# A change to a kernel

A Trainium2 kernel in raw Bass for eight cores. Each change is traced through the code before it is run; then its result is given, and at the end why.

## The inputs

From the reference program:

~~~python
kernel_name = 'mk_xattn_ffn_d2_seqx_r8_f94c9b'
~~~

The reference program's inputs, by name, type and shape, before any split over the cores:

~~~text
x: float32 [128, 64, 128]
ctx_1024: float32 [128, 64, 128]
L0_xattn_Wq: float32 [128, 512]
L0_xattn_Wk: float32 [128, 512]
L0_xattn_Wv: float32 [128, 512]
L0_xattn_Wo: float32 [512, 128]
L0_xattn_bo: float32 [128]
L0_ffn_scale: float32 [128]
L0_ffn_gate_w: float32 [16, 128]
L0_ffn_gate_b: float32 [16]
L0_ffn_mlp1_w: float32 [16, 256, 128]
L0_ffn_mlp1_b: float32 [16, 256]
L0_ffn_mlp2_w: float32 [16, 128, 128]
L0_ffn_mlp2_b: float32 [16, 128]
L1_xattn_Wq: float32 [128, 128]
L1_xattn_Wk: float32 [128, 128]
L1_xattn_Wv: float32 [128, 128]
L1_xattn_Wo: float32 [128, 128]
L1_xattn_bo: float32 [128]
L1_ffn_choice: float32 [8, 128]
L1_ffn_W1: float32 [8, 128, 512]
L1_ffn_W2: float32 [8, 512, 128]
~~~

## The kernel

This version passes the check below. Parts that the changes do not touch are left out, as marked.

~~~python
from contextlib import ExitStack
import concourse.bass as bass
from concourse import mybir
F32 = mybir.dt.float32
F32R = mybir.dt.float32r
U32 = mybir.dt.uint32
I32 = mybir.dt.int32
ALU = mybir.AluOpType
ACT = mybir.ActivationFunctionType
AX = mybir.AxisListType
CORES = 8
TILES = 2
P = 128
D = 128
SEQ = 64
TILE = 512
SUBS = TILE // P
ROWS = TILE // SEQ
H0, DH0 = 8, 64
H1, DH1 = 16, 8
HB = H1 // 2
E0, K0 = 16, 4
E1, K1, F1 = 8, 2, 512
C1 = F1 // P
BIASED = 3
BLOCKS = (TILE * K1 - P) // P + E1
SLOTS = BLOCKS * P
PER_EXPERT = TILE // P
GROUP = 4
GROUPS = -(-BLOCKS // GROUP)
RING = 6
EPS = 1e-5
ALPHA, LIMIT = 1.702, 7.0
LOW = -3.0e38
PACK = {}
# ... lines 36 to 39 left out
PACK_WIDTH = sum(w for _, w in PACK.values())
ROW_WIDTH = 2 * D + E0
def first_keys(t):
    steps = [("ctx_split", 0), ("combine", 0), ("combine", 1)] if t == 0 else []
    steps += [("ln_stats", 1), ("k0", 0), ("k0", 1), ("ln_apply", 1)]
    for j in range(2, H0):
        steps += [("k0", j)]
        if j == 3:
            steps += [("T", 1)]
        if (j, t) == (5, 0):
            steps += [("w10", 0)]
        if j >= 4:
            steps += [("v0", j - 4)]
    return steps
def first_scores(t):
    steps = []
    for j in range(SUBS + 3):
        if j < SUBS:
            steps += [("S0", j), ("exp0", j), ("v0", 4 + j)]
        if 0 <= j - 1 < SUBS:
            steps += [("norm0", j - 1)]
        if 0 <= j - 2 < SUBS:
            steps += [("PT0", j - 2)]
        if 0 <= j - 3 < SUBS:
            steps += [("PV0", j - 3)]
    return steps
def first_routes(t):
    late = [("w20", 0)] if t == 0 else []
    steps = [("res0", 0), ("ln_stats", 2)] + late + [("ln_apply", 2), ("T", 2), ("gate", 0), ("route_a", 0),
                                                     ("route_b", 0), ("route_c", 0)]
    return steps
def first_experts():
    steps = []
    for e in range(E0 + 3):
        if 0 <= e - 3:
            steps += [("acc0", e - 3)]
        if e - 3 == BIASED - 1:
            steps += [("rT", 0)]
        if e < E0:
            steps += [("h0", e)]
        if 0 <= e - 1 < E0:
            steps += [("s0", e - 1)]
        if 0 <= e - 2 < E0:
            steps += [("y0", e - 2)]
        if e - 3 == BIASED - 1:
            steps += [("rb", 0)]
    return steps
def second_keys():
    return [("k1", 0), ("v1", 0), ("v1", 1)]
def second_scores():
    steps = [("ln_stats", 3), ("ln_apply", 3), ("T", 3), ("q1", 0)]
    for j in range(SUBS + 3):
        if j < SUBS:
            steps += [("S1", j), ("exp1", j)]
        if 0 <= j - 1 < SUBS:
            steps += [("norm1", j - 1)]
        if 0 <= j - 2 < SUBS:
            steps += [("PT1", j - 2)]
        if 0 <= j - 3 < SUBS:
            steps += [("PV1", j - 3)]
    return steps
def second_routes():
    return [("oT", 0), ("wo", 0), ("res1", 0), ("ln_stats", 4), ("ln_apply", 4), ("T", 4), ("gate", 1),
            ("route_a", 1), ("route_b", 1), ("rank", 0), ("place", 0), ("scatter", 0), ("route_c", 1), ("share", 0)]
def second_experts():
    steps = [("fetch", b) for b in range(RING)] + [("turn", 0)]
    for b in range(BLOCKS + 2):
        if b < BLOCKS:
            steps += [("h1", b)]
        if 0 <= b - 1 < BLOCKS:
            steps += [("s1", b - 1)]
        if 0 <= b - 2:
            steps += [("y1", b - 2)]
            if b - 2 + RING < BLOCKS:
                steps += [("fetch", b - 2 + RING)]
            if (b - 2) % GROUP == GROUP - 1 or b - 2 == BLOCKS - 1:
                steps += [("put", (b - 2) // GROUP)]
        if b % GROUP == 1 and b // GROUP + 1 < GROUPS:
            steps += [("turn", b // GROUP + 1)]
    return steps + [("get", s) for s in range(SUBS)] + [("acc1", s) for s in range(SUBS)] + [("store", 0)]
def of(t, steps):
    return [(name, j, t) for name, j in steps]
def braid(x, y):
    out, n = [], 0
    for i, step in enumerate(x):
        out.append(step)
        upto = n if step[0] == "gate" else len(y) * (i + 1) // len(x)
        out += y[n:upto]
        n = upto
    return out
ATTENTION = (of(0, first_keys(0)) + of(1, [("ctx_split", 0)]) + of(0, first_scores(0))
# ... lines 131 to 134 left out
EXPERTS = [step for experts in (first_experts(), second_experts()) for t in range(TILES) for step in of(t, experts)]
BEHIND = "00000000000000000000000000000000000000000000000000000022200000000904340051100030014310000031000055300823143040324232020060311027002040000000100010100130001042322360452240143024026600"
def woven():
    steps, left = [], list(EXPERTS)
    for step, digit in zip(ATTENTION, BEHIND):
        n = int(digit, 36)
        steps += [step] + left[:n]
        left = left[n:]
    return steps + left
SCHEDULE = woven()
TURNS = [s for s in first_experts() if s[0] in ("h0", "y0")]
BLOCK_TURNS = [s for s in second_experts() if s[0] in ("turn", "h1")]
def last_of_group(b):
    return min(b - b % GROUP + GROUP, BLOCKS) - 1
def banks_of(name, j, t=0):
    if (name, j) in TURNS:
        return [5 + TURNS.index((name, j)) % 3]
    if name in ("rT", "rb"):
        return banks_of("y0", BIASED - 1)
    if name == "k0":
        return [j % 2]
    if name == "v0":
        return [2 + j % 2]
    if name == "v1":
        return [2 + j]
    if name in ("k1", "q1", "gate", "rank", "oT"):
        return [0]
    if name == "wo":
        return [1]
    if name == "T":
        return [4]
    if name == "S0":
        return [j % 2]
    if name == "PT0":
        return [2 + j % 2]
    if name == "S1":
        return [0, 1]
    if name == "PT1":
        return [2, 3]
    if name in ("PV0", "PV1"):
        return [4] if j == SUBS - 1 else []
    if name in ("turn", "h1"):
        n = BLOCK_TURNS.index((name, j))
        return [(5, 6, 3)[n % 3]] if t else [5 + n % 2]
    if name == "y1":
        return [(7, 2)[j // GROUP % 2] if t else 7] if j == last_of_group(j) else []
    return []
USES = {b: [s for s in SCHEDULE if b in banks_of(*s)] for b in range(8)}
def use(bank, name, j, t):
    return USES[bank].index((name, j, t)) + 1
ROUTE_STEPS = 8
def build_program(nc, x, ctxT, qk0, vo0, pack, rows, b20, w10T, w20T, w11, w21, out):
    with ExitStack() as ctx:
        def sb(name, shape, dt=F32):
            return ctx.enter_context(nc.sbuf_tensor(name, shape, dt))
        def sem(name):
            return ctx.enter_context(nc.semaphore(name))
        def per_tile(name, shape, dt=F32):
            return [sb(f"{name}_{t}", shape, dt) for t in range(TILES)]
        def sems(name):
            return [sem(f"{name}_{t}") for t in range(TILES)]
        A_hi = sb("A_hi", [P, H0, D], F32R)
        A_lo = sb("A_lo", [P, H0, D], F32R)
# ... lines 198 to 205 left out
        def weight(name):
            at, width = PACK[name]
            return packed[:, at:at + width]
# ... lines 209 to 212 left out
        ident = sb("ident", [P, P])
        minus_half = sb("minus_half", [P, 2, SUBS])
        ones = sb("ones", [P, P])
        earlier = sb("earlier", [P, P])
        zeros = sb("zeros", [P, D])
        above = sb("above", [P, PER_EXPERT])
        before = sb("before", [P, E1, E1 * PER_EXPERT])
        block_at = sb("block_at", [P, BLOCKS])
        row_at = sb("row_at", [P, 1])
        band = sb("band", [P, HB])
        bands = sb("bands", [P, H1])
        ctx_t = per_tile("ctx_t", [P, TILE])
        x_in = per_tile("x_in", [P, SUBS, D])
        x1 = per_tile("x1", [P, SUBS, D])
        x3 = per_tile("x3", [P, SUBS, D])
        acc = x_in
        z = per_tile("z", [P, SUBS, D])
        zT = per_tile("zT", [P, TILE])
        st = per_tile("st", [P, SUBS, 6])
        mv = per_tile("mv", [P, SUBS, 2])
        vv = per_tile("vv", [P, 2, SUBS])
        rs = per_tile("rs", [P, 2, SUBS])
# ... lines 235 to 253 left out
        over = per_tile("over", [P, E1, PER_EXPERT])
        summed = per_tile("summed", [P, E1, E1 * PER_EXPERT])
        base = per_tile("base", [P, E1])
        pos = per_tile("pos", [P, SUBS, E1])
        p8 = per_tile("p8", [P, SUBS, 8])
        slot = per_tile("slot", [P, SUBS * K1], U32)
        passed = per_tile("passed", [P, BLOCKS, E1 - 1])
        owner = per_tile("owner", [P, BLOCKS])
# ... lines 262 to 268 left out
        tz = sb("tz", [P, SUBS, D])
# ... lines 270 to 275 left out
        xT0 = sb("xT0", [P, SLOTS])
# ... lines 277 to 281 left out
        g0, s0, th1, s1 = work[:, 0:3, :], work[:, 3:6, :], work[:, 6:8, :], work[:, 8:12, :]
        raw10 = work[:, 0:4, :]
        kp_flat = kp[:, :, :].rearrange("p h n -> p (h n)")
        half = H0 * D
        a_flat = [a[:, :, :].rearrange("p h d -> p (h d)").bitcast(F32) for a in (A_hi, A_lo)]
        xb = [[a_flat[P * b // half][:, P * b % half:P * b % half + P] for b in range(BLOCKS)],
              [kp_flat[:, P * b:P * b + P] for b in range(BLOCKS)]]
        xb_group = [[a_flat[TILE * g // half][:, TILE * g % half:TILE * g % half + TILE] for g in range(GROUPS)],
                    [kp_flat[:, TILE * g:TILE * g + TILE] for g in range(GROUPS)]]
        xT = [xT0[:, :], kp_flat[:, SLOTS:2 * SLOTS]]
        y_rows = xT
        picked = [v[:, 0:SUBS * K1 * D] for v in xT]
        slots_in = [nc.dram_tensor(f"slots_in_{t}", [SLOTS, D], F32, kind="Internal").ap() for t in range(TILES)]
        w12 = nc.dram_tensor("w12", [P * E1, 2 * F1], F32, kind="Internal").ap()
        slots_out = [nc.dram_tensor(f"slots_out_{t}", [SLOTS, D], F32, kind="Internal").ap() for t in range(TILES)]
        ps01 = ctx.enter_context(nc.psum_tensor("ps01", [P, 2, TILE], F32))
        ps23 = ctx.enter_context(nc.psum_tensor("ps23", [P, 2, TILE], F32))
        ps4 = ctx.enter_context(nc.psum_tensor("ps4", [P, TILE], F32))
        ps56 = ctx.enter_context(nc.psum_tensor("ps56", [P, 2, TILE], F32))
        ps7 = ctx.enter_context(nc.psum_tensor("ps7", [P, TILE], F32))
        BANK = [ps01[:, 0, :], ps01[:, 1, :], ps23[:, 0, :], ps23[:, 1, :], ps4[:, :],
                ps56[:, 0, :], ps56[:, 1, :], ps7[:, :]]
        full = [sem(f"full{b}") for b in range(8)]
        free = [sem(f"free{b}") for b in range(8)]
        loaded = {n: sem(f"loaded_{n}") for n in ("qk0", "vo0", "pack", "rows", "b20", "w10", "w20")}
        x_loaded, ctx_loaded, stored = sems("x_loaded"), sems("ctx_loaded"), sem("stored")
        pool_drained = sem("pool_drained")
        waited_apart = sem("waited_apart")
        consts = sem("consts")
        prep_products = sem("prep_products")
# ... lines 312 to 315 left out
        zeroed = sem("zeroed")
# ... lines 317 to 321 left out
        scattered = sems("scattered")
        block_loaded = [[sem(f"block_loaded_{t}_{g}") for g in range(GROUPS)] for t in range(TILES)]
        fetched = [sem(f"fetched_{i}") for i in range(RING)]
        y1_done = sem("y1_done")
        share_step = sems("share_step")
        put_done = sems("put_done")
        get_done = [[sem(f"get_done_{t}_{s}") for s in range(SUBS)] for t in range(TILES)]
        acc_step = sems("acc_step")
        banding = sem("banding")
        bn_done = sems("bn_done")
        var_ready = sems("var_ready")
        rstd_ready = sems("rstd_ready")
        z_ready = sems("z_ready")
        z2_ready = sems("z2_ready")
# ... lines 336 to 351 left out
        th1_ready = sems("th1_ready")
        def wait_full(eng, b, name, j, t):
            eng.wait_ge(full[b], use(b, name, j, t))
        def wait_emptied(eng, b, name, j, t):
            eng.wait_ge(free[b], use(b, name, j, t))
        def wait_free(eng, b, name, j, t):
            if use(b, name, j, t) > 1:
                eng.wait_ge(free[b], use(b, name, j, t) - 1)
        def wait_y1_done(eng, n):
            t, j = n // BLOCKS, n % BLOCKS
            if j == last_of_group(j):
                wait_full(eng, banks_of("y1", j, t)[0], "y1", j, t)
            else:
                eng.wait_ge(y1_done, (BLOCKS - GROUPS) * t + j - j // GROUP + 1)
        def wait_apart(eng, s, value):
            eng.wait_ge(s, value)
            eng.sem_inc(waited_apart, 1)
        def probabilities(eng, j, t):
            e = ex0[:, j, :].rearrange("p (h m) -> p h m", h=H0)
            eng.wait_ge(inv_done[t], j + 1)
            eng.tensor_tensor(e, e, ri[t][:, j, :].unsqueeze(2).to_broadcast([P, H0, SEQ]),
                              ALU.mult).then_inc(prob_ready[t], 1)
        block = ctx.enter_context(nc.Block())
        @block.sync
        def _(sp):
            sp.dma_start(ex[:, 0, :], qk0).then_inc(loaded["qk0"], 16)
            sp.dma_start(ctx_t[0][:, :], ctxT[0]).then_inc(ctx_loaded[0], 16)
            sp.dma_start(x_in[0][:, :, :], x[0]).then_inc(x_loaded[0], 16)
            sp.dma_start(pt[:, 0, :], vo0).then_inc(loaded["vo0"], 16)
            sp.dma_start(rows_b[:, :], rows.broadcast_to([P, ROW_WIDTH])).then_inc(loaded["rows"], 16)
            sp.dma_start(raw10, w10T).then_inc(loaded["w10"], 16)
            sp.dma_start(ctx_t[1][:, :], ctxT[1]).then_inc(ctx_loaded[1], 16)
            sp.dma_start(x_in[1][:, :, :], x[1]).then_inc(x_loaded[1], 16)
            sp.dma_start(packed[:, :], pack).then_inc(loaded["pack"], 16)
            sp.dma_start(b2r[:, :], b20).then_inc(loaded["b20"], 16)
            sp.dma_start(w20[:, :, :], w20T).then_inc(loaded["w20"], 16)
            sp.dma_start(w12[:, 0:F1], w11.rearrange("p e f -> (p e) f")).then_inc(joined, 16)
            sp.dma_start(w12[:, F1:2 * F1].rearrange("(p e) n -> p e n", e=E1),
                         w21.rearrange("p (e c) d -> p e (c d)", c=C1)).then_inc(joined, 16)
            sp.wait_ge(consts, 1)
            for t in range(TILES):
                sp.dma_start(slots_in[t].rearrange("(b p) d -> p b d", p=P),
                             zeros[:, :].unsqueeze(1).to_broadcast([P, BLOCKS, D])).then_inc(zeroed, 16)
            for name, j, t in SCHEDULE:
                if name == "scatter":
                    sp.wait_ge(scattered[t], 16 * SUBS * K1)
                    for g in range(GROUPS):
                        n = min(GROUP, BLOCKS - GROUP * g)
                        rows_in = slots_in[t][TILE * g:TILE * g + P * n, :].rearrange("(b p) d -> p b d", p=P)
                        sp.dma_start(xb_group[t][g][:, 0:P * n].rearrange("p (b d) -> p b d", d=D),
                                     rows_in).then_inc(block_loaded[t][g], 16)
                elif name == "put":
                    b = min(GROUP * j + GROUP, BLOCKS) - 1
                    wait_emptied(sp, banks_of("y1", b, t)[0], "y1", b, t)
                    rows_out = slots_out[t][TILE * j:P * b + P, :].rearrange("(b p) d -> p b d", p=P)
                    sp.dma_start(rows_out, y_rows[t][:, TILE * j:P * b + P].rearrange("p (b d) -> p b d", d=D)
                                 ).then_inc(put_done[t], 16)
                elif name == "store":
                    sp.wait_ge(acc_step[t], SUBS * K1)
                    sp.dma_start(out[t], acc[t][:, :, :]).then_inc(stored, 16)
            sp.wait_ge(stored, 16 * TILES)
        @block.tensor
        def _(pe):
            def mm3(dst, l_hi, l_lo, r_hi, r_lo):
                pe.matmul(dst, l_hi, r_lo, start=True, stop=False)
                pe.matmul(dst, l_lo, r_hi, start=False, stop=False)
                return pe.matmul(dst, l_hi, r_hi, start=False, stop=True)
            for name, j, t in SCHEDULE:
# ... lines 420 to 431 left out
                elif name == "k0":
# ... lines 433 to 436 left out
                    wait_free(pe, b, name, j, t)
                    mm3(BANK[b], A_hi[:, j, :], A_lo[:, j, :], op_hi[:, :], op_lo[:, :]).then_inc(full[b], 1)
                elif name == "v0":
                    if j == 0:
# ... lines 441 to 445 left out
                    pe.matmul(BANK[b][0:SEQ, :], seq, Cw[:, 0, :, :], start=True, stop=True)
                    pe.matmul(BANK[b][SEQ:P, :], seq, Cw[:, 1, :, :], start=True, stop=True).then_inc(full[b], 1)
                elif name == "k1":
                    if t == 0:
                        pe.wait_ge(loaded["pack"], 16)
                    wait_free(pe, 0, name, j, t)
                    pe.matmul(BANK[0], wk1, ctx_t[t][:, :], start=True, stop=True).then_inc(full[0], 1)
                elif name == "T":
                    if t == 0 and j == 1:
                        pe.wait_ge(consts, 1)
                    pe.wait_ge(z_ready[t], j)
                    wait_free(pe, b, name, j, t)
                    src = tz if j == 2 else z[t]
                    for s in range(SUBS):
                        mm = pe.transpose(BANK[b][:, P * s:P * s + P], src[:, s, :], ident[:, :])
                    mm.then_inc(full[b], 1)
                elif name == "S0":
                    if j == 0:
                        wait_emptied(pe, 4, "T", 1, t)
                        wait_emptied(pe, 1, "k0", H0 - 1, t)
                    wait_free(pe, b, name, j, t)
                    for r in range(2):
# ... lines 468 to 477 left out
                elif name == "PV0":
                    wait_emptied(pe, 2 + j % 2, "PT0", j, t)
                    if j == 0:
                        wait_emptied(pe, banks_of("v0", ROWS - 1)[0], "v0", ROWS - 1, t)
                        wait_free(pe, 4, name, SUBS - 1, t)
                    for i in range(H0 // 2):
# ... lines 484 to 607 left out
                elif name == "turn":
                    pe.wait_ge(block_loaded[t][j], 16)
                    wait_free(pe, b, name, j, t)
                    for i in range(min(GROUP, BLOCKS - GROUP * j)):
                        mm = pe.transpose(BANK[b][:, P * i:P * i + P], xb[t][GROUP * j + i], ident[:, :])
                    mm.then_inc(full[b], 1)
                elif name == "h1":
                    if j % GROUP == 0:
                        wait_emptied(pe, banks_of("turn", j // GROUP, t)[0], "turn", j // GROUP, t)
                    n = BLOCKS * t + j
                    pe.wait_ge(fetched[n % RING], 16 * (n // RING + 1))
# ... lines 619 to 621 left out
                                       xT[t][:, P * j:P * j + P], start=True, stop=True, skip_group_check=True)
                    mm.then_inc(full[b], 1)
                elif name == "y1":
                    hb, last = banks_of("h1", j, t)[0], last_of_group(j)
                    yb = banks_of(name, last, t)[0]
                    wait_emptied(pe, hb, "h1", j, t)
                    if j % GROUP == 0:
                        wait_free(pe, yb, name, last, t)
                    n = BLOCKS * t + j
                    for c in range(C1):
                        mm = pe.matmul(BANK[yb][:, P * (j % GROUP):P * (j % GROUP) + P],
                                       s1[:, j % 4, P * c:P * c + P], w12_at[:, n % RING, F1 + D * c:F1 + D * c + D],
                                       start=(c == 0), stop=(c == C1 - 1), skip_group_check=True)
                    mm.then_inc(full[yb] if j == last else y1_done, 1)
        @block.scalar
        def _(act):
            def copy_out(b, dst, name, j, t, **how):
                wait_full(act, b, name, j, t)
                act.activation(dst, BANK[b], ACT.Copy, **how).then_inc(free[b], 1)
            for name, j, t in SCHEDULE:
                banks = banks_of(name, j, t)
# ... lines 643 to 702 left out
                elif name == "h0":
                    wait_emptied(act, b, name, j, t)
                    if j >= 3:
                        wait_full(act, banks_of("y0", j - 3)[0], "y0", j - 3, t)
                    act.activation(s0[:, j % 3, :], g0[:, j % 3, :], ACT.Tanh,
                                   scale=ALPHA / 2).then_inc(tanh_done[t], 1)
# ... lines 709 to 716 left out
                elif name == "h1":
                    if j >= 2:
                        wait_emptied(act, banks_of(name, j - 2, t)[0], name, j - 2, t)
                    wait_full(act, b, name, j, t)
                    act.activation(th1[:, j % 2, :], BANK[b], ACT.Tanh, scale=0.5).then_inc(th1_ready[t], 1)
# ... lines 722 to 725 left out
        def _(dve):
            def row_max(b, name, j, t):
                wait_full(dve, b, name, j, t)
                m = mx[t][:, j % 2, HB * b:HB * b + HB] if name == "S1" else mx0[t][:, j, :]
                dve.tensor_reduce(m, BANK[b].rearrange("p (h m) -> p h m", h=8), AX.X, ALU.max,
                                  negate=True).then_inc(max_done[t], 1)
            def layer_norm(dst, src, kind, t):
                for s in range(SUBS):
                    ins = dve.tensor_scalar(dst[:, s, :], src[:, s, :], mv[t][:, s, 0:1], rs[t][:, kind, s:s + 1],
                                            ALU.subtract, ALU.mult)
                return ins
            def part_wv1():
                dve.wait_ge(loaded["pack"], 16)
                for r in range(2):
                    pairs = wv1[:, r, :].rearrange("p (i r d) -> p i r d", r=2, d=DH1)
                    ins = dve.memset(pairs[:, :, 1 - r, :], 0.0)
                ins.then_inc(prep_v, 1)
            def mark_bands():
                dve.wait_ge(consts, 1)
                dve.tensor_reduce(bands[:, :], ident[:, :].rearrange("p (h d) -> p h d", d=DH1), AX.X,
                                  ALU.add).then_inc(banding, 1)
                dve.wait_ge(banding, 1)
                dve.tensor_tensor(band[:, :], bands[:, 0:HB], bands[:, HB:H1], ALU.add).then_inc(banding, 1)
            for name, j, t in SCHEDULE:
                banks = banks_of(name, j, t)
# ... lines 751 to 757 left out
                elif name == "v0":
                    wait_full(dve, b, name, j, t)
                    dve.tensor_copy(vp[:, j, :], BANK[b]).then_inc(free[b], 1)
                elif name == "ln_stats":
                    src = x_in[t] if j == 1 else x1[t] if j < 4 else x3[t]
# ... lines 763 to 766 left out
                    elif j == 3:
                        wait_emptied(dve, banks_of("y0", E0 - 1)[0], "y0", E0 - 1, t)
                    else:
                        wait_emptied(dve, 1, "wo", 0, t)
                    for s in range(SUBS):
                        ins = dve.bn_stats(st[t][:, s, :], src[:, s, :])
                    ins.then_inc(bn_done[t], 1)
                    wait_apart(dve, bn_done[t], 2 * j - 1)
                    for s in range(SUBS):
                        ins = dve.bn_aggr(mv[t][:, s, :], st[t][:, s, :])
                    ins.then_inc(bn_done[t], 1)
                    dve.wait_ge(bn_done[t], 2 * j)
                    var = mv[t][:, :, 1]
                    ins = dve.tensor_scalar(vv[t][:, 0, :], var, EPS, None, ALU.add)
                    if j == 2:
                        ins = dve.tensor_scalar(vv[t][:, 1, :], var, 1.0 + EPS, EPS * EPS, ALU.mult, ALU.add)
                    ins.then_inc(var_ready[t], 1)
                elif name == "ln_apply":
                    src = x_in[t] if j == 1 else x1[t] if j < 4 else x3[t]
                    if j == 2:
                        dve.wait_ge(rstd_ready[t], j)
                        layer_norm(tz, src, 1, t).then_inc(z_ready[t], 1)
                    dve.wait_ge(rstd_ready[t], j)
                    if j == 3:
                        dve.wait_ge(x1z_ready[t], 1)
                    layer_norm(z[t], src, 0, t).then_inc(z2_ready[t] if j == 2 else z_ready[t], 1)
                elif name == "ctx_split":
                    dve.wait_ge(ctx_hi_done[t], 1)
                    dve.tensor_tensor(op_lo[:, :], ctx_t[t][:, :], op_hi[:, :].bitcast(F32),
# ... lines 796 to 802 left out
                elif name == "exp1":
# ... lines 804 to 806 left out
                    dve.tensor_tensor(ex1[j % 3][:, TILE:2 * TILE].rearrange("p (h m) -> p h m", h=HB),
                                      BANK[1].rearrange("p (h m) -> p h m", h=HB),
                                      mx[t][:, j % 2, HB:H1].unsqueeze(2).to_broadcast([P, HB, SEQ]),
                                      ALU.add).then_inc(free[1], 1)
                elif name == "norm0":
                    wait_emptied(dve, j % 2, "S0", j, t)
# ... lines 813 to 815 left out
                elif name == "norm1":
                    dve.wait_ge(exp_done[t], j + 1)
                    dve.tensor_reduce(sm[t][:, j % 2, :], ex1[j % 3].rearrange("p (h m) -> p h m", h=H1),
                                      AX.X, ALU.add).then_inc(sum_done[t], 1)
                    dve.wait_ge(sum_done[t], j + 1)
                    dve.reciprocal(ri1[t][:, j, :], sm[t][:, j % 2, :]).then_inc(inv_done[t], 1)
# ... lines 822 to 926 left out
                elif name == "place":
# ... lines 928 to 957 left out
                    dve.wait_ge(place_step[t], 6)
                    dve.tensor_reduce(owner[t][:, :], passed[t][:, :, :], AX.X, ALU.add).then_inc(place_step[t], 1)
                    dve.wait_ge(place_step[t], 7)
                    dve.tensor_scalar(rows_at[t][:, :], owner[t][:, :], row_at[:, 0:1], None,
                                      ALU.add).then_inc(owner_ready[t], 1)
                elif name == "share":
                    wide = [P, K1, SUBS, E1]
# ... lines 965 to 969 left out
                    dve.scalar_tensor_tensor(out=mine[t][:, :, :, :], in0=mine[t][:, :, :, :], scalar=0.5,
                                             in1=r1[t][:, :, :].unsqueeze(1).to_broadcast(wide), op0=ALU.mult,
                                             op1=ALU.mult).then_inc(share_step[t], 1)
                    dve.wait_ge(share_step[t], 2)
                    dve.tensor_reduce(share[t][:, :, :], mine[t][:, :, :, :], AX.X,
                                      ALU.add).then_inc(share_step[t], 1)
                elif name == "turn":
                    wait_full(dve, b, name, j, t)
                    n = P * min(GROUP, BLOCKS - GROUP * j)
                    dve.tensor_copy(xT[t][:, TILE * j:TILE * j + n], BANK[b][:, 0:n]).then_inc(free[b], 1)
                elif name == "put":
                    last = min(GROUP * j + GROUP, BLOCKS) - 1
                    yb = banks_of("y1", last, t)[0]
                    wait_full(dve, yb, "y1", last, t)
                    n = P * (last + 1 - GROUP * j)
                    dve.tensor_copy(y_rows[t][:, TILE * j:TILE * j + n], BANK[yb][:, 0:n]).then_inc(free[yb], 1)
                elif name == "acc1":
                    dve.wait_ge(get_done[t][j], 16 * K1)
                    if j == 0:
                        dve.wait_ge(share_step[t], 3)
                    for k in range(K1):
                        if k:
                            dve.wait_ge(acc_step[t], K1 * j + k)
                        at = D * (K1 * j + k)
                        dve.scalar_tensor_tensor(out=acc[t][:, j, :], in0=picked[t][:, at:at + D],
                                                 scalar=share[t][:, k, j:j + 1], in1=(acc if k else x3)[t][:, j, :],
                                                 op0=ALU.mult, op1=ALU.add).then_inc(acc_step[t], 1)
                elif t == 0 and (name, j) == ("PV0", SUBS - 1):
                    mark_bands()
                    part_wv1()
        @block.gpsimd
        def _(pool):
            pool.memset(ident[:, :], 0.0)
            pool.memset(minus_half[:, :, :], -0.5)
            pool.memset(ones[:, :], 1.0)
            pool.memset(earlier[:, :], 1.0)
            pool.memset(zeros[:, :], 0.0)
            pool.memset(before[:, :, :], float(P))
            for t in range(TILES):
                for gl, mt, n, k in ((gl0[t], mt0[t], E0, K0), (gl1[t], mt1[t], E1, K1)):
# ... lines 1010 to 1019 left out
            pool.iota(above[:, :], pattern=[[P, PER_EXPERT]], base=0, channel_multiplier=0,
                      allow_small_or_imprecise_dtypes=True)
            pool.iota(block_at[:, :], pattern=[[P, BLOCKS]], base=0, channel_multiplier=0,
                      allow_small_or_imprecise_dtypes=True)
            pool.iota(row_at[:, :], pattern=[[0, 1]], base=0, channel_multiplier=E1,
                      allow_small_or_imprecise_dtypes=True)
            pool.drain().then_inc(consts, 1)
            for name, j, t in SCHEDULE:
                if name == "ln_stats":
# ... lines 1029 to 1032 left out
                    if j in (1, 3):
# ... lines 1034 to 1036 left out
                        pool.tensor_tensor(dst[:, :, :], src[:, :, :], bo.unsqueeze(1).to_broadcast([P, SUBS, D]),
                                           ALU.add).then_inc(bias_added[t], 1)
                elif name == "w10":
                    pool.wait_ge(w10_hi_done, 1)
                    pool.tensor_tensor(w10_lo[:, :, :], raw10.rearrange("p a (b i) -> p (a b) i", i=P),
                                       w10_hi[:, :, :].bitcast(F32), ALU.subtract).then_inc(w10_split, 1)
                elif name == "scatter":
                    if t == 0:
                        pool.wait_ge(zeroed, 16 * TILES)
                    pool.wait_ge(z_ready[t], 4)
                    pool.wait_ge(slot_ready[t], 1)
                    for s in range(SUBS):
                        for k in range(K1):
                            at = slot[t][:, K1 * s + k:K1 * s + k + 1]
                            pool.indirect_dma_start(out=slots_in[t], out_offset=bass.IndirectOffsetOnAxis(ap=at, axis=0),
                                                    in_=z[t][:, s, :], in_offset=None).then_inc(scattered[t], 16)
                elif name == "fetch":
                    n = BLOCKS * t + j
                    if j == 0:
# ... lines 1056 to 1060 left out
                    pool.indirect_dma_start(out=w12_at[:, n % RING, :], out_offset=None, in_=w12,
                                            in_offset=bass.IndirectOffsetOnAxis(ap=rows_at[t][:, j:j + 1], axis=0)
                                            ).then_inc(fetched[n % RING], 16)
                elif name == "get":
                    if j == 0:
                        pool.wait_ge(put_done[t], 16 * GROUPS)
                    for k in range(K1):
                        at = slot[t][:, K1 * j + k:K1 * j + k + 1]
                        to = D * (K1 * j + k)
                        pool.indirect_dma_start(out=picked[t][:, to:to + D], out_offset=None, in_=slots_out[t],
                                                in_offset=bass.IndirectOffsetOnAxis(ap=at, axis=0)
                                                ).then_inc(get_done[t][j], 16)
                elif name == "norm0" and t == 1:
                    probabilities(pool, j, t)
                elif name == "ln_apply" and j == 2:
                    pool.wait_ge(z2_ready[t], 1)
                    pool.tensor_tensor(x1[t][:, :, :], x1[t][:, :, :], z[t][:, :, :],
                                       ALU.add).then_inc(x1z_ready[t], 1)
                elif name == "s0":
                    pool.wait_ge(th0_ready[t], j + 1)
                    pool.tensor_tensor(s0[:, j % 3, :], s0[:, j % 3, :], g0[:, j % 3, :],
                                       ALU.mult).then_inc(s0_ready[t], 1)
def kernel(**inputs):
    import numpy as _np
    from concourse.bass_utils import run_bass_kernel_spmd as _run
    v = {k: _np.asarray(a) for k, a in inputs.items()}
    B, S, Dm = v["x"].shape
    T = B * S // TILE
    def in_halves(w):
        return w.reshape(2, H0 // 2, DH0, Dm).transpose(0, 2, 1, 3).reshape(2 * DH0, H0 // 2 * Dm)
    def by_parity(w):
        return w.reshape(H0 // 2, 2, DH0, Dm).transpose(1, 2, 0, 3).reshape(2 * DH0, H0 // 2 * Dm)
# ... lines 1093 to 1113 left out
    args = {name: nc.dram_tensor(name, a.shape, mybir.dt.from_np(a.dtype), kind="ExternalInput").ap()
            for name, a in maps[0].items()}
    out = nc.dram_tensor("out", [per_core, P, SUBS, Dm], F32, kind="ExternalOutput").ap()
# ... lines 1117 to 1120 left out
~~~

## The check

Each version is built for the chip and then run in the instruction-level simulator with its race detector on. The run must end, and the outputs must be finite and agree with the reference within bounds. A version can fail by a data race, a semaphore race, a deadlock, NaN or inf, wrong values, a read of memory that it has not written, or a refusal by the build. The simulator fills memory that was never written with NaN and refuses most reads of bytes that still belong to an earlier tile.

## Change 1, to the kernel above

~~~diff
--- before.py
+++ after.py
@@ -29,6 +29,9 @@
 GROUP = 4
 GROUPS = -(-BLOCKS // GROUP)
 RING = 6
+PARTS = [(GROUP * g, min(GROUP, BLOCKS - GROUP * g)) for g in range(GROUPS - 1)]
+PARTS += [(GROUP * (GROUPS - 1), BLOCKS - GROUP * (GROUPS - 1) - 1), (BLOCKS - 1, 1)]
+SPARE = TILE * K1
 EPS = 1e-5
 ALPHA, LIMIT = 1.702, 7.0
 LOW = -3.0e38
@@ -112,11 +115,15 @@
             steps += [("y1", b - 2)]
             if b - 2 + RING < BLOCKS:
                 steps += [("fetch", b - 2 + RING)]
-            if (b - 2) % GROUP == GROUP - 1 or b - 2 == BLOCKS - 1:
-                steps += [("put", (b - 2) // GROUP)]
+            for n, (first, size) in enumerate(PARTS):
+                if first + size == b - 1:
+                    steps += [("put", n), ("send", n)]
         if b % GROUP == 1 and b // GROUP + 1 < GROUPS:
             steps += [("turn", b // GROUP + 1)]
-    return steps + [("get", s) for s in range(SUBS)] + [("acc1", s) for s in range(SUBS)] + [("store", 0)]
+        if b == GROUP - 1:
+            steps += [("ids", 0)]
+    return steps + [("back", 0), ("back", 1), ("acc1", 0), ("acc1", 1), ("store", 0), ("acc1", 2), ("acc1", 3),
+                    ("store", 1)]
 def of(t, steps):
     return [(name, j, t) for name, j in steps]
 def braid(x, y):
@@ -144,8 +151,11 @@
 SCHEDULE = woven()
 TURNS = [s for s in first_experts() if s[0] in ("h0", "y0")]
 BLOCK_TURNS = [s for s in second_experts() if s[0] in ("turn", "h1")]
-def last_of_group(b):
-    return min(b - b % GROUP + GROUP, BLOCKS) - 1
+def part_of(b):
+    return next(n for n, (first, size) in enumerate(PARTS) if first <= b < first + size)
+def last_of_part(b):
+    first, size = PARTS[part_of(b)]
+    return first + size - 1
 def banks_of(name, j, t=0):
     if (name, j) in TURNS:
         return [5 + TURNS.index((name, j)) % 3]
@@ -177,7 +187,7 @@
         n = BLOCK_TURNS.index((name, j))
         return [(5, 6, 3)[n % 3]] if t else [5 + n % 2]
     if name == "y1":
-        return [(7, 2)[j // GROUP % 2] if t else 7] if j == last_of_group(j) else []
+        return [(7, 2)[part_of(j) % 2] if t else 7] if j == last_of_part(j) else []
     return []
 USES = {b: [s for s in SCHEDULE if b in banks_of(*s)] for b in range(8)}
 def use(bank, name, j, t):
@@ -214,11 +224,12 @@
         minus_half = sb("minus_half", [P, 2, SUBS])
         ones = sb("ones", [P, P])
         earlier = sb("earlier", [P, P])
-        zeros = sb("zeros", [P, D])
+        blank = sb("blank", [P, D + 2])
         above = sb("above", [P, PER_EXPERT])
         before = sb("before", [P, E1, E1 * PER_EXPERT])
         block_at = sb("block_at", [P, BLOCKS])
         row_at = sb("row_at", [P, 1])
+        own = sb("own", [P, BLOCKS])
         band = sb("band", [P, HB])
         bands = sb("bands", [P, H1])
         ctx_t = per_tile("ctx_t", [P, TILE])
@@ -227,6 +238,9 @@
         x3 = per_tile("x3", [P, SUBS, D])
         acc = x_in
         z = per_tile("z", [P, SUBS, D])
+        zx = per_tile("zx", [P, SUBS, D + 1 + 8])
+        xb0 = sb("xb0", [P, BLOCKS, D + 2])
+        ids = per_tile("ids", [P, BLOCKS], U32)
         zT = per_tile("zT", [P, TILE])
         st = per_tile("st", [P, SUBS, 6])
         mv = per_tile("mv", [P, SUBS, 2])
@@ -255,7 +269,8 @@
         summed = per_tile("summed", [P, E1, E1 * PER_EXPERT])
         base = per_tile("base", [P, E1])
         pos = per_tile("pos", [P, SUBS, E1])
-        p8 = per_tile("p8", [P, SUBS, 8])
+        p8 = [v[:, :, D + 1:D + 9] for v in zx]
+        second = per_tile("second", [P, BLOCKS])
         slot = per_tile("slot", [P, SUBS * K1], U32)
         passed = per_tile("passed", [P, BLOCKS, E1 - 1])
         owner = per_tile("owner", [P, BLOCKS])
@@ -282,18 +297,13 @@
         g0, s0, th1, s1 = work[:, 0:3, :], work[:, 3:6, :], work[:, 6:8, :], work[:, 8:12, :]
         raw10 = work[:, 0:4, :]
         kp_flat = kp[:, :, :].rearrange("p h n -> p (h n)")
-        half = H0 * D
-        a_flat = [a[:, :, :].rearrange("p h d -> p (h d)").bitcast(F32) for a in (A_hi, A_lo)]
-        xb = [[a_flat[P * b // half][:, P * b % half:P * b % half + P] for b in range(BLOCKS)],
-              [kp_flat[:, P * b:P * b + P] for b in range(BLOCKS)]]
-        xb_group = [[a_flat[TILE * g // half][:, TILE * g % half:TILE * g % half + TILE] for g in range(GROUPS)],
-                    [kp_flat[:, TILE * g:TILE * g + TILE] for g in range(GROUPS)]]
-        xT = [xT0[:, :], kp_flat[:, SLOTS:2 * SLOTS]]
+        xb = [xb0, kp_flat[:, 0:BLOCKS * (D + 2)].rearrange("p (b d) -> p b d", d=D + 2)]
+        xT = [xT0[:, :], kp_flat[:, H0 * TILE - SLOTS:H0 * TILE]]
         y_rows = xT
         picked = [v[:, 0:SUBS * K1 * D] for v in xT]
-        slots_in = [nc.dram_tensor(f"slots_in_{t}", [SLOTS, D], F32, kind="Internal").ap() for t in range(TILES)]
+        slots_in = [nc.dram_tensor(f"slots_in_{t}", [SLOTS, D + 2], F32, kind="Internal").ap() for t in range(TILES)]
         w12 = nc.dram_tensor("w12", [P * E1, 2 * F1], F32, kind="Internal").ap()
-        slots_out = [nc.dram_tensor(f"slots_out_{t}", [SLOTS, D], F32, kind="Internal").ap() for t in range(TILES)]
+        y_tok = [nc.dram_tensor(f"y_tok_{t}", [SPARE + 1, D], F32, kind="Internal").ap() for t in range(TILES)]
         ps01 = ctx.enter_context(nc.psum_tensor("ps01", [P, 2, TILE], F32))
         ps23 = ctx.enter_context(nc.psum_tensor("ps23", [P, 2, TILE], F32))
         ps4 = ctx.enter_context(nc.psum_tensor("ps4", [P, TILE], F32))
@@ -324,8 +334,9 @@
         fetched = [sem(f"fetched_{i}") for i in range(RING)]
         y1_done = sem("y1_done")
         share_step = sems("share_step")
-        put_done = sems("put_done")
-        get_done = [[sem(f"get_done_{t}_{s}") for s in range(SUBS)] for t in range(TILES)]
+        marked = sems("marked")
+        sent = sems("sent")
+        back_done = [[sem(f"back_done_{t}_{h}") for h in range(2)] for t in range(TILES)]
         acc_step = sems("acc_step")
         banding = sem("banding")
         bn_done = sems("bn_done")
@@ -359,10 +370,10 @@
                 eng.wait_ge(free[b], use(b, name, j, t) - 1)
         def wait_y1_done(eng, n):
             t, j = n // BLOCKS, n % BLOCKS
-            if j == last_of_group(j):
+            if j == last_of_part(j):
                 wait_full(eng, banks_of("y1", j, t)[0], "y1", j, t)
             else:
-                eng.wait_ge(y1_done, (BLOCKS - GROUPS) * t + j - j // GROUP + 1)
+                eng.wait_ge(y1_done, (BLOCKS - len(PARTS)) * t + j - part_of(j) + 1)
         def wait_apart(eng, s, value):
             eng.wait_ge(s, value)
             eng.sem_inc(waited_apart, 1)
@@ -391,25 +402,25 @@
             sp.wait_ge(consts, 1)
             for t in range(TILES):
                 sp.dma_start(slots_in[t].rearrange("(b p) d -> p b d", p=P),
-                             zeros[:, :].unsqueeze(1).to_broadcast([P, BLOCKS, D])).then_inc(zeroed, 16)
+                             blank[:, :].unsqueeze(1).to_broadcast([P, BLOCKS, D + 2])).then_inc(zeroed, 16)
             for name, j, t in SCHEDULE:
                 if name == "scatter":
                     sp.wait_ge(scattered[t], 16 * SUBS * K1)
                     for g in range(GROUPS):
                         n = min(GROUP, BLOCKS - GROUP * g)
                         rows_in = slots_in[t][TILE * g:TILE * g + P * n, :].rearrange("(b p) d -> p b d", p=P)
-                        sp.dma_start(xb_group[t][g][:, 0:P * n].rearrange("p (b d) -> p b d", d=D),
-                                     rows_in).then_inc(block_loaded[t][g], 16)
-                elif name == "put":
-                    b = min(GROUP * j + GROUP, BLOCKS) - 1
-                    wait_emptied(sp, banks_of("y1", b, t)[0], "y1", b, t)
-                    rows_out = slots_out[t][TILE * j:P * b + P, :].rearrange("(b p) d -> p b d", p=P)
-                    sp.dma_start(rows_out, y_rows[t][:, TILE * j:P * b + P].rearrange("p (b d) -> p b d", d=D)
-                                 ).then_inc(put_done[t], 16)
+                        sp.dma_start(xb[t][:, GROUP * g:GROUP * g + n, :], rows_in).then_inc(block_loaded[t][g], 16)
+                elif name == "back":
+                    if j == 0:
+                        sp.wait_ge(sent[t], 16 * BLOCKS)
+                    half = y_tok[t][TILE * j:TILE * j + TILE, :].rearrange("(s p k) d -> p s (k d)", p=P, k=K1)
+                    sp.dma_start(picked[t][:, TILE * j:TILE * j + TILE].rearrange("p (s n) -> p s n", s=SUBS // 2),
+                                 half).then_inc(back_done[t][j], 16)
                 elif name == "store":
-                    sp.wait_ge(acc_step[t], SUBS * K1)
-                    sp.dma_start(out[t], acc[t][:, :, :]).then_inc(stored, 16)
-            sp.wait_ge(stored, 16 * TILES)
+                    sp.wait_ge(acc_step[t], SUBS // 2 * K1 * (j + 1))
+                    half = slice(SUBS // 2 * j, SUBS // 2 * j + SUBS // 2)
+                    sp.dma_start(out[t][:, half, :], acc[t][:, half, :]).then_inc(stored, 16)
+            sp.wait_ge(stored, 32 * TILES)
         @block.tensor
         def _(pe):
             def mm3(dst, l_hi, l_lo, r_hi, r_lo):
@@ -455,9 +466,9 @@
                         pe.wait_ge(consts, 1)
                     pe.wait_ge(z_ready[t], j)
                     wait_free(pe, b, name, j, t)
-                    src = tz if j == 2 else z[t]
-                    for s in range(SUBS):
-                        mm = pe.transpose(BANK[b][:, P * s:P * s + P], src[:, s, :], ident[:, :])
+                    src = tz if j == 2 else zx[t] if j == 4 else z[t]
+                    for s in range(SUBS):
+                        mm = pe.transpose(BANK[b][:, P * s:P * s + P], src[:, s, 0:D], ident[:, :])
                     mm.then_inc(full[b], 1)
                 elif name == "S0":
                     if j == 0:
@@ -609,7 +620,7 @@
                     pe.wait_ge(block_loaded[t][j], 16)
                     wait_free(pe, b, name, j, t)
                     for i in range(min(GROUP, BLOCKS - GROUP * j)):
-                        mm = pe.transpose(BANK[b][:, P * i:P * i + P], xb[t][GROUP * j + i], ident[:, :])
+                        mm = pe.transpose(BANK[b][:, P * i:P * i + P], xb[t][:, GROUP * j + i, 0:D], ident[:, :])
                     mm.then_inc(full[b], 1)
                 elif name == "h1":
                     if j % GROUP == 0:
@@ -622,14 +633,15 @@
                                        xT[t][:, P * j:P * j + P], start=True, stop=True, skip_group_check=True)
                     mm.then_inc(full[b], 1)
                 elif name == "y1":
-                    hb, last = banks_of("h1", j, t)[0], last_of_group(j)
+                    hb, last = banks_of("h1", j, t)[0], last_of_part(j)
+                    first = PARTS[part_of(j)][0]
                     yb = banks_of(name, last, t)[0]
                     wait_emptied(pe, hb, "h1", j, t)
-                    if j % GROUP == 0:
+                    if j == first:
                         wait_free(pe, yb, name, last, t)
                     n = BLOCKS * t + j
                     for c in range(C1):
-                        mm = pe.matmul(BANK[yb][:, P * (j % GROUP):P * (j % GROUP) + P],
+                        mm = pe.matmul(BANK[yb][:, P * (j - first):P * (j - first) + P],
                                        s1[:, j % 4, P * c:P * c + P], w12_at[:, n % RING, F1 + D * c:F1 + D * c + D],
                                        start=(c == 0), stop=(c == C1 - 1), skip_group_check=True)
                     mm.then_inc(full[yb] if j == last else y1_done, 1)
@@ -731,7 +743,7 @@
                                   negate=True).then_inc(max_done[t], 1)
             def layer_norm(dst, src, kind, t):
                 for s in range(SUBS):
-                    ins = dve.tensor_scalar(dst[:, s, :], src[:, s, :], mv[t][:, s, 0:1], rs[t][:, kind, s:s + 1],
+                    ins = dve.tensor_scalar(dst[:, s, 0:D], src[:, s, :], mv[t][:, s, 0:1], rs[t][:, kind, s:s + 1],
                                             ALU.subtract, ALU.mult)
                 return ins
             def part_wv1():
@@ -789,7 +801,7 @@
                     dve.wait_ge(rstd_ready[t], j)
                     if j == 3:
                         dve.wait_ge(x1z_ready[t], 1)
-                    layer_norm(z[t], src, 0, t).then_inc(z2_ready[t] if j == 2 else z_ready[t], 1)
+                    layer_norm(zx[t] if j == 4 else z[t], src, 0, t).then_inc(z2_ready[t] if j == 2 else z_ready[t], 1)
                 elif name == "ctx_split":
                     dve.wait_ge(ctx_hi_done[t], 1)
                     dve.tensor_tensor(op_lo[:, :], ctx_t[t][:, :], op_hi[:, :].bitcast(F32),
@@ -978,13 +990,19 @@
                     n = P * min(GROUP, BLOCKS - GROUP * j)
                     dve.tensor_copy(xT[t][:, TILE * j:TILE * j + n], BANK[b][:, 0:n]).then_inc(free[b], 1)
                 elif name == "put":
-                    last = min(GROUP * j + GROUP, BLOCKS) - 1
-                    yb = banks_of("y1", last, t)[0]
-                    wait_full(dve, yb, "y1", last, t)
-                    n = P * (last + 1 - GROUP * j)
-                    dve.tensor_copy(y_rows[t][:, TILE * j:TILE * j + n], BANK[yb][:, 0:n]).then_inc(free[yb], 1)
+                    first, n = PARTS[j]
+                    yb = banks_of("y1", first + n - 1, t)[0]
+                    wait_full(dve, yb, "y1", first + n - 1, t)
+                    dve.tensor_copy(y_rows[t][:, P * first:P * first + P * n],
+                                    BANK[yb][:, 0:P * n]).then_inc(free[yb], 1)
+                elif name == "ids":
+                    for g in range(GROUPS):
+                        dve.wait_ge(block_loaded[t][g], 16)
+                    dve.tensor_tensor(second[t][:, :], xb[t][:, :, D + 1], own[:, :], ALU.is_gt).then_inc(marked[t], 1)
+                    dve.wait_ge(marked[t], 1)
+                    dve.tensor_tensor(ids[t][:, :], xb[t][:, :, D], second[t][:, :], ALU.add).then_inc(marked[t], 1)
                 elif name == "acc1":
-                    dve.wait_ge(get_done[t][j], 16 * K1)
+                    dve.wait_ge(back_done[t][j // 2], 16)
                     if j == 0:
                         dve.wait_ge(share_step[t], 3)
                     for k in range(K1):
@@ -1003,7 +1021,9 @@
             pool.memset(minus_half[:, :, :], -0.5)
             pool.memset(ones[:, :], 1.0)
             pool.memset(earlier[:, :], 1.0)
-            pool.memset(zeros[:, :], 0.0)
+            pool.memset(blank[:, 0:D], 0.0)
+            pool.memset(blank[:, D:D + 1], float(SPARE))
+            pool.memset(blank[:, D + 1:D + 2], 0.0)
             pool.memset(before[:, :, :], float(P))
             for t in range(TILES):
                 for gl, mt, n, k in ((gl0[t], mt0[t], E0, K0), (gl1[t], mt1[t], E1, K1)):
@@ -1020,6 +1040,11 @@
             pool.iota(above[:, :], pattern=[[P, PER_EXPERT]], base=0, channel_multiplier=0,
                       allow_small_or_imprecise_dtypes=True)
             pool.iota(block_at[:, :], pattern=[[P, BLOCKS]], base=0, channel_multiplier=0,
+                      allow_small_or_imprecise_dtypes=True)
+            for t in range(TILES):
+                pool.iota(zx[t][:, :, D], pattern=[[K1 * P, SUBS]], base=0, channel_multiplier=K1,
+                          allow_small_or_imprecise_dtypes=True)
+            pool.iota(own[:, :], pattern=[[P, BLOCKS]], base=1, channel_multiplier=1,
                       allow_small_or_imprecise_dtypes=True)
             pool.iota(row_at[:, :], pattern=[[0, 1]], base=0, channel_multiplier=E1,
                       allow_small_or_imprecise_dtypes=True)
@@ -1049,7 +1074,7 @@
                         for k in range(K1):
                             at = slot[t][:, K1 * s + k:K1 * s + k + 1]
                             pool.indirect_dma_start(out=slots_in[t], out_offset=bass.IndirectOffsetOnAxis(ap=at, axis=0),
-                                                    in_=z[t][:, s, :], in_offset=None).then_inc(scattered[t], 16)
+                                                    in_=zx[t][:, s, 0:D + 2], in_offset=None).then_inc(scattered[t], 16)
                 elif name == "fetch":
                     n = BLOCKS * t + j
                     if j == 0:
@@ -1061,15 +1086,17 @@
                     pool.indirect_dma_start(out=w12_at[:, n % RING, :], out_offset=None, in_=w12,
                                             in_offset=bass.IndirectOffsetOnAxis(ap=rows_at[t][:, j:j + 1], axis=0)
                                             ).then_inc(fetched[n % RING], 16)
-                elif name == "get":
+                elif name == "send":
+                    first, n = PARTS[j]
                     if j == 0:
-                        pool.wait_ge(put_done[t], 16 * GROUPS)
-                    for k in range(K1):
-                        at = slot[t][:, K1 * j + k:K1 * j + k + 1]
-                        to = D * (K1 * j + k)
-                        pool.indirect_dma_start(out=picked[t][:, to:to + D], out_offset=None, in_=slots_out[t],
-                                                in_offset=bass.IndirectOffsetOnAxis(ap=at, axis=0)
-                                                ).then_inc(get_done[t][j], 16)
+                        pool.wait_ge(marked[t], 2)
+                    yb = banks_of("y1", first + n - 1, t)[0]
+                    wait_emptied(pool, yb, "y1", first + n - 1, t)
+                    for b in range(first, first + n):
+                        at = ids[t][:, b:b + 1]
+                        pool.indirect_dma_start(out=y_tok[t], out_offset=bass.IndirectOffsetOnAxis(ap=at, axis=0),
+                                                in_=y_rows[t][:, P * b:P * b + P],
+                                                in_offset=None).then_inc(sent[t], 16)
                 elif name == "norm0" and t == 1:
                     probabilities(pool, j, t)
                 elif name == "ln_apply" and j == 2:
~~~

### Trace

1. The hunks, in order.
   - `PARTS` and `SPARE` are added.
   - `second_experts` gains `send`, `ids` and `back`, splits `store`, and drops `get`.
   - `part_of`/`last_of_part` replace `last_of_group`, and the `y1` banks follow parts.
   - `blank` replaces `zeros`. `own`, `zx`, `xb0`, `ids` and `second` are new. `p8` becomes a view of `zx`.
   - `xb` for tile 0 leaves `A_hi`/`A_lo`; `xb` and `xT` for tile 1 move within `kp`.
   - `slots_in` rows widen to 130, and `y_tok` replaces `slots_out`.
   - Semaphores `marked`, `sent` and `back_done` replace `put_done` and `get_done`.
   - SP, PE, DVE and Pool follow these names. Pool adds two memsets and iotas for `zx` column D and `own`.

2. Constants. BLOCKS = (1024-128)//128 + 8 = 15, SLOTS = 1920, GROUPS = 4. PARTS = (0,4), (4,4), (8,4), (12,2), (14,1), so five parts. SPARE = 1024. `first + size == b - 1` gives puts at b = 5, 9, 13, 15, 16, each just after `y1` of its last block (3, 7, 11, 13, 14). Since `range(17)` ends at 16, all five are emitted.

3. Does `y1_done` still count right? The non-last blocks are 0, 1, 2, 4, 5, 6, 8, 9, 10, 12, ten per tile, and 15 - 5 = 10. Block 4 gives 4-1+1 = 4, block 12 gives 12-3+1 = 10, and tile 1 block 0 gives 11. The formula agrees with the increments.

4. Banks. Tile 0 keeps `y1` on bank 7; tile 1 runs 7, 2, 7, 2, 7. `wait_free(pe, yb, name, last, t)` runs at `j == first`, and `put` increments `free[yb]` once per part, so USES and increments match. Columns are P*(j-first), 0..511 at most. Block 14 opens its own use of the bank after put 3 (for tile 0) frees it. No PE write meets a DVE read of the same bank.

5. Does the weave break order? The BEHIND digits sum to 206 and the two first-expert lists hold 132 steps, so 74 tile-0 second-expert steps lie between tile-1 attention steps. The added steps shift that placement. Every printed wait on the new steps refers to an earlier step of the same SCHEDULE: `ids` waits loads issued at `scatter`, `send` waits `put` and `ids`, `back` waits the sends. `ids` sits at b = 3, before send 0 at b = 5. No cycle arises from these.

6. Tile-1 space in `kp`. `xb[1]` takes 15*130 = 1950 elements of 4096, and `xT[1]` takes 2176..4095. They are disjoint. The old layout ended at 3840, so 3840..4095 is new; it lies within head 7, whose head slice (3584..4095) was already overlaid. Its attention readers precede the tile-1 scatter in the schedule.

7. Who writes `zx` before the scatter reads 0:130? Columns 0..127 come from `layer_norm(zx[t] ...)` at j == 4, counted in `z_ready`, and `T` 4 reads the same buffer. Column 128 comes from the iota before `pool.drain().then_inc(consts, 1)`. Column 129 is `p8` column 0, written in the left-out routing before `slot_ready`. Scatter waits `z_ready` 4 and `slot_ready` 1; at tile 0 also `zeroed`, which SP issued only after `consts`. All three are covered, subject to the hidden `p8` lines.

8. Are the row numbers right? The iota gives 256*s + 2*p, which is K1 times the token. `own` is 128*b + p + 1, one more than the slot. If `p8` holds sorted slot numbers plus one, the larger slot compares equal (0) and the smaller compares greater (1), matching `slot` column order 0, 1. If `p8` held bare slots, only adjacent slots could fail. The scaling in the left-out lines (partly left out: kernel) settles which; `base=1` fits the plus-one form, and nothing printed contradicts it.

9. Blank slots. `blank` column 128 is 1024.0 and column 129 is 0.0, so `second` is 0 and the id is 1024. `y_tok` has 1025 rows, so this is in bounds. The other 1024 rows each get one writer, so `back`, which reads rows 0..1023 only, reads written memory.

10. The spare row: 1920-1024 = 896 slots all name row 1024, within one send and across sends without waits. Is this a race? The Trainium skill's DMA page says repeated indices in one scatter leave one writer's data and asks for unique indices; it also says two DMAs through one engine are not ordered. So the winner in row 1024 is undefined. No line reads row 1024, so values cannot suffer. A detector resolving runtime rows and treating same-queue writes as unordered could still report write against write. The passing scatter also leaves several indirect writes to `slots_in` outstanding, which rules out a detector that charges whole tensors without queue order, but those rows are distinct. This residual doubt stays open.

11. `send` reads. `wait_emptied` on the `y1` bank follows the DVE copy into `y_rows`, so each part is written before Pool sends it. Overwriting `xT` by `put` is safe for `h1`: PE increments `full` after the earlier `h1` matmuls of that part. Later `turn` copies write other columns.

12. `back` writes `picked`, the first 1024 columns of `xT`. SP waits 16*15 = 240, the full total of `sent[t]`, so all reads of `y_rows` and writes of `y_tok` have landed. Back 1 follows the same wait. `(s p k) d -> p s (k d)` has s = 2, p = 128, k = 2: 512 rows. Destination D*(2*s + k) equals the `at` in `acc1`.

13. Stores. `acc_step` reaches 4 after subtiles 0 and 1, and 8 at the end; store waits 4 and 8. Halves are disjoint, so DVE writing subtile 2 does not meet store 0. Four DMAs raise `stored` to 64 = 32*2. `back_done[t][j // 2]` has one DMA each, wait 16.

14. DVE `ids`. It waits all four `block_loaded`, waits `marked` 1 between dependent operations, and writes U32 as `slot` is. `own` is ordered by the `consts` wait in `mark_bands`. Both operands start at partition 0, so the two-quadrant hazard does not apply. Pool waits `marked` 2 before reading `ids`.

15. Space and names. Growth is about 4384 + 7800 + 300 - 256, near 12 KiB per partition; the total cannot be formed. Whether left-out lines use `zeros` or `a_flat` is not visible; the printed uses are all converted.

16. Forecast: the counts, bounds and orders close. The riskiest new access is the scatter into `y_tok`; its useful rows close by `sp.wait_ge(sent[t], 16 * BLOCKS)`. The repeated spare row is a possible race report but is never read. A pass is likelier than a race; the hidden `p8` scaling and space are smaller doubts.

Verdict before the run: it passes the check (chance of passing: 66 in 100).

### Result

The version failed with a data race.

~~~text
RaceCondition: Single-core race (core 0)
WRITE(y_tok_0) without proper synchronization with prior op WRITE(y_tok_0) that updates sent_0 to 16, but this WRITE only waited on sent_0 >= 0. Both are SDMA packets (numbered per (queue, engine) ring, over the whole run, in the order their producers registered them): prior is packets on SWDGE queue 0 (qPoolDynamic) engines 8,9,10,11,12,13,14,15 (#18 on engine 0); current is packets on SWDGE queue 0 (qPoolDynamic) engines 8,9,10,11,12,13,14,15 (#19 on engine 0): the two DMAs spray these bytes over their engines differently (or the simulator does not know which engine moves which byte of one o [cut]
Prior Instruction I-3236 :  PL DMACopy out=[dt.float32@y_tok_0_set:[[128, 1025], [1, 128]]] in=[dt.float32@xT0_set:[[1920, 128], [1, 128]], dt.uint32@ids_0_set:[[15, 128], [1, 1]], R[Pool_last_index]] queue=qPoolDynamic mode=Copy oob_is_err=True cce_op=AluOpType.bypass single_packet=False ant_dge_precooked=False  update:S[sent_0]+=16
Current Instruction I-3238 :  PL DMACopy out=[dt.float32@y_tok_0_set:[[128, 1025], [1, 128]]] in=[dt.float32@xT0_set+128:[[1920, 128], [1, 128]], dt.uint32@ids_0_set+1:[[15, 128], [1, 1]], R[Pool_last_index]] queue=qPoolDynamic mode=Copy oob_is_err=True cce_op=AluOpType.bypass single_packet=False ant_dge_precooked=False  update:S[sent_0]+=16
~~~

## Trying a fix

Step 10 found this: I-3236 sends block 0 and I-3238 block 1, both updating `sent_0`, the current one having waited only for 0. Blank slots of both blocks likely name row 1024 of `y_tok_0`. Each blank slot needs its own row; the message's end is cut.

~~~diff
--- before.py
+++ after.py
@@ -225,5 +225,4 @@
         ones = sb("ones", [P, P])
         earlier = sb("earlier", [P, P])
-        blank = sb("blank", [P, D + 2])
         above = sb("above", [P, PER_EXPERT])
         before = sb("before", [P, E1, E1 * PER_EXPERT])
@@ -304,5 +303,5 @@
         slots_in = [nc.dram_tensor(f"slots_in_{t}", [SLOTS, D + 2], F32, kind="Internal").ap() for t in range(TILES)]
         w12 = nc.dram_tensor("w12", [P * E1, 2 * F1], F32, kind="Internal").ap()
-        y_tok = [nc.dram_tensor(f"y_tok_{t}", [SPARE + 1, D], F32, kind="Internal").ap() for t in range(TILES)]
+        y_tok = [nc.dram_tensor(f"y_tok_{t}", [SPARE + SLOTS, D], F32, kind="Internal").ap() for t in range(TILES)]
         ps01 = ctx.enter_context(nc.psum_tensor("ps01", [P, 2, TILE], F32))
         ps23 = ctx.enter_context(nc.psum_tensor("ps23", [P, 2, TILE], F32))
@@ -403,5 +402,5 @@
             for t in range(TILES):
                 sp.dma_start(slots_in[t].rearrange("(b p) d -> p b d", p=P),
-                             blank[:, :].unsqueeze(1).to_broadcast([P, BLOCKS, D + 2])).then_inc(zeroed, 16)
+                             xb0[:, :, :]).then_inc(zeroed, 16)
             for name, j, t in SCHEDULE:
                 if name == "scatter":
@@ -1022,7 +1021,8 @@
             pool.memset(ones[:, :], 1.0)
             pool.memset(earlier[:, :], 1.0)
-            pool.memset(blank[:, 0:D], 0.0)
-            pool.memset(blank[:, D:D + 1], float(SPARE))
-            pool.memset(blank[:, D + 1:D + 2], 0.0)
+            pool.memset(xb0[:, :, 0:D], 0.0)
+            pool.iota(xb0[:, :, D], pattern=[[P, BLOCKS]], base=SPARE, channel_multiplier=1,
+                      allow_small_or_imprecise_dtypes=True)
+            pool.memset(xb0[:, :, D + 1:D + 2], 0.0)
             pool.memset(before[:, :, :], float(P))
             for t in range(TILES):
~~~

A blank slot now carries 1024 + 128*b + p, at most 2943 in 2944 rows, so no two writes share a row. `xb0` serves as the fill source: Pool waits for both `zeroed` transfers before scattering, and SP waits `scattered` before reloading it. SBUF use falls by `blank`. What remains is the hidden scaling of `p8`, on which the useful rows' uniqueness rests, and any later fault that the race hid. Chance of passing: 80 in 100.

The patched version passed the check.

The pass bears out the cause: the token rows go out through the same unordered `send` loop, and only the blanks' ids, the size of `y_tok` and the buffer that the fill reads changed. The patch cures the fault and adds no wait. It gives up the compact `y_tok`, now 2944 rows instead of 1025, and ties `xb0` to the fill. The scaling of `p8`, in left-out lines, was not tested alone, and the patched version was not run on a chip.

## Why change 1 failed

The deciding rule is the Trainium skill's DMA page: a later DMA's write is not ordered after an earlier DMA's write, even through one engine, without a wait on the earlier one's semaphore. The report is between two scatters; the page also asks that destination indices be unique within one scatter.

Before the change no row had two unordered writers: each `put` wrote its own range of `slots_out`, and the scatters into `slots_in` named distinct slots.

On a chip the lost writes would touch only row 1024, and `back` reads rows 0 to 1023. Only the checker objects.

The trace in hindsight. Step 10 had the fault: "896 slots all name row 1024, within one send and across sends without waits", with the skill page's rule against it. It then moved to "No line reads row 1024, so values cannot suffer" and left the race open, and step 16 forecast a pass. A dead row settles values, but the check also fails on a data race, whether or not the bytes are read.

Step 10 itself noted that the outstanding writes to `slots_in` in the passing kernel go to distinct rows, so their pass said nothing for a repeated row.

Step 12's wait of 240 orders `back` after all sends, not the sends among themselves, so step 16's closing line `sp.wait_ge(sent[t], 16 * BLOCKS)` did not answer the doubt. The patched version keeps that wait and the unordered sends, and passes with a separate row for each blank.

To carry over. When a change sends padding slots through indirect scatters, list the destination row of every padding slot: if several DMAs with no semaphore wait or explicit drain between them name the same row, expect a write-write race report even when nothing reads that row. The DMA page asks that the rows within one scatter be distinct as well.
